# A change to a kernel

A Trainium2 kernel in raw Bass. Each change is traced through the code before it is run; then its result is given, and at the end why.

## The inputs

From the reference program:

~~~python
kernel_name = 'mk_hybrid_d1_jaxref_r8_2d2a67'
~~~

The reference program's inputs, by name, type and shape:

~~~text
L0_attn_a_q: float32 [16, 512, 128]
L0_attn_a_Wq: float32 [128, 128]
L0_attn_a_Wk: float32 [128, 128]
L0_attn_a_Wv: float32 [128, 128]
L0_attn_a_Wo: float32 [128, 128]
L0_attn_a_gamma: float32 [16]
L0_attn_b_norm_weight: float32 [128]
L0_attn_b_Lambda_re: float32 [32]
L0_attn_b_Lambda_im: float32 [32]
L0_attn_b_log_step: float32 [32]
L0_attn_b_B_re: float32 [32, 128]
L0_attn_b_B_im: float32 [32, 128]
L0_attn_b_C_re: float32 [128, 32]
L0_attn_b_C_im: float32 [128, 32]
L0_attn_b_D: float32 [128]
L0_ffn_ln_w: float32 [128]
L0_ffn_ln_b: float32 [128]
L0_ffn_Wqkv: float32 [1536, 128]
L0_ffn_Wout_l: float32 [128, 512]
L0_ffn_rt_q: float32 [1, 128]
L0_ffn_rt_kv: float32 [1, 128]
L0_ffn_gamma: float32 [128]
L0_ffn_Wq: float32 [512, 128]
L0_ffn_Wkv: float32 [1024, 128]
L0_ffn_Wout_h: float32 [128, 512]
L0_ffn_null_kv: float32 [2, 8, 64]
L0_ffn_null_q: float32 [128]
~~~

## The kernel

This version passes the check below. Parts that the changes do not touch are left out, as marked.

~~~python
from contextlib import ExitStack
import numpy as np
import concourse.bass as bass
from concourse import mybir
F32 = mybir.dt.float32
BF16 = mybir.dt.bfloat16
ALU = mybir.AluOpType
ACT = mybir.ActivationFunctionType
AX = mybir.AxisListType.X
P = 128
B, S, E = 16, 512, 128
NT = S // P
T = B * NT
BANK = 512
RH, RD = 16, 8
HEADS = [(u % 4) * 4 + u // 4 for u in range(RH)]
RCOLS = sum(P * (t + 1) for t in range(NT))
RDIAG = [P * t for t in range(NT)]
RREST = [0, 2 * BANK - P, 2 * BANK, BANK]
H, DH, W = 8, 64, 64
HP = H // 2
NQ, NKV = 64, 128
ITERS = 50
FETCH = 9.0 / 8.0
UNITS = 2 * NT
HU = H // 2
# ... lines 27 to 59 left out
def wait(e, sem, v):
    if isinstance(v, int) and v <= 0:
        return
    e.wait_ge(sem, v)
def apart(e):
    e.nop(nofuse=True)
def in_pairs(e, step):
    for i in range(B // 2):
        step(i)
# ... lines 69 to 85 left out
        self.e, self.sem, self.n = e, sem, 0
# ... lines 87 to 90 left out
def stage_rbf(nc, K, A):
    with ExitStack() as ctx:
        sb = lambda n, s, d=F32: ctx.enter_context(nc.sbuf_tensor("r_" + n, s, d))
        ps = lambda n, s, d=F32: ctx.enter_context(nc.psum_tensor("r_" + n, s, d))
        sem = Semaphores(nc, ctx, "r_")
# ... lines 96 to 110 left out
        ot = sb("ot", [P, S])
# ... lines 112 to 119 left out
        s_w = sem("w")
# ... lines 121 to 144 left out
        s_ot = sem("ot")
        s_wo = sem("wo")
        s_xa = sem("xa")
        s_bn = sem("bn")
        USES = 5
# ... lines 150 to 155 left out
        NORMS = 6 * RD
# ... lines 157 to 164 left out
        heads = HEADS
# ... lines 166 to 173 left out
        def _(sp):
            x_d = A["x"].rearrange("(t p) d -> p t d", p=P)
            for q in range(len(XQ) - 1):
                t = slice(XQ[q], XQ[q + 1])
                if q == 1:
                    sp.wait_ge(s_w, 16 * len(K["first"]))
                sp.dma_start(K["x"][:, t, :], x_d[:, t, :]).then_inc(s_x[q], 16)
            sp.wait_ge(s_one, 1)
            for o in range(2):
                for e in range(2):
                    at = NORMS + 3 * (1 - o)
                    sp.dma_start(rows_d[o, at:at + 3, e], ones[:]).then_inc(s_on, 16)
            sp.wait_ge(s_on, 16 * 4)
# ... lines 187 to 191 left out
            def batch(b, par):
                for o in range(2):
                    sp.wait_ge(s_p3, 3 * b + o + 1)
# ... lines 195 to 200 left out
                sp.wait_ge(s_p3, 3 * b + 3)
                for o in range(2):
                    for half in range(2):
                        at = NORMS + 3 * o
# ... lines 205 to 207 left out
                sp.wait_ge(s_wm, MAIN * (b + 1))
                sp.wait_ge(s_wn, SIDE * (b + 1))
                wait(sp, s_dg, PAIRS * (b - 1))
                wait(sp, s_of, PAIRS * (b - 1))
                if b == 0:
# ... lines 213 to 219 left out
                    for c in range(HH // 2):
                        sp.wait_ge(s_early[c], 16 * 4)
# ... lines 222 to 227 left out
                sp.wait_ge(s_ld[par], loaded(b))
            for b in range(B):
                batch(b, b % 2)
                if b == 1:
                    for dst, src in K["later"]:
                        sp.dma_start(dst, src).then_inc(s_late, 16)
            sp.wait_ge(s_late, 16 * len(K["later"]))
        @block.tensor
        def _(pe):
            def use(b, k):
                wait(pe, s_me, USES * b + k)
# ... lines 239 to 281 left out
            def values(b, par, q, piece):
                if piece == 0:
                    pe.wait_ge(s_mv, PAIRS * b + 2 * q + 2)
                    if q == 0:
                        pe.wait_ge(s_me, USES * (b + 1))
                        wait(pe, s_ot, b)
                for t, on in PIECES[piece]:
                    at, n, q0 = (RDIAG[t], P, P * t) if on else (RREST[t], P * t, 0)
# ... lines 290 to 302 left out
            def output(b, done):
                pe.wait_ge(s_ot, b + 1)
                pe.wait_ge(s_me, done)
                wait(pe, s_xa, b)
                for j in range(NT):
                    mm = nc.tensor.matmul(misc[:, j * P:(j + 1) * P], ot[:, j * P:(j + 1) * P], K["wo"][:],
                                          start=True, stop=True)
                mm.then_inc(s_wo, 1)
            pe.wait_ge(s_w, 16 * len(K["first"]))
# ... lines 312 to 331 left out
        def _(act):
            for dst, src in K["first"]:
                act.dma_start(dst, src).then_inc(s_w, 16)
# ... lines 335 to 339 left out
            def squares(b, o):
                act.wait_ge(s_mp, USES * b + 2 + o)
                nc.scalar.activation(sq[:, o, :], misc[:], ACT.Square).then_inc(s_sq, 1)
            def first_part(b, k):
                if k == 3:
                    act.wait_ge(s_mp, USES * b + k + 1)
# ... lines 346 to 351 left out
                nc.scalar.activation(dst, src, ACT.Copy, scale=(None, -2.0, 1.0, 1.0)[k]).then_inc(s_p1, 1)
            def leave_values(b):
                act.wait_ge(s_pv, 4 * (b + 1))
                wait(act, s_wo, b)
                nc.scalar.activation(ot[:], acc[:], ACT.Copy).then_inc(s_ot, 1)
            def leave(b, k):
# ... lines 358 to 362 left out
                act.wait_ge(s_mp, USES * b + k + 1)
                if k == 0:
                    nc.scalar.activation(zt[:], misc[:], ACT.Copy).then_inc(s_me, 1)
                else:
# ... lines 367 to 369 left out
                    nc.scalar.activation(vp[:, b % 2].rearrange("p j g (q c) -> p j g q c", q=4)[:, :, :, :, 0:RD],
                                         misc[:].rearrange("p (j g q d) -> p j g q d", j=NT, g=4, q=4),
                                         ACT.Copy).then_inc(s_me, 1)
            def exps(n, e, cols, ready, done):
                h = heads[2 * (n % PAIRS) + e]
                act.wait_ge(ready, n + 1)
                nc.scalar.activation(pr[:, n % RING, e, cols], dist[:, e, cols], ACT.Exp,
                                     scale=K["negc"][:, h:h + 1]).then_inc(done, 1)
# ... lines 378 to 397 left out
        def _(dve):
# ... lines 399 to 406 left out
            def scaled(tiles, k):
                link(nc.vector.tensor_scalar(rstd[:, tiles], K["mv"][:, tiles, 1], 1e-5, None, ALU.add))
                dve.wait_ge(s_sd, k)
                link(nc.vector.reciprocal(rstd[:, tiles], rstd[:, tiles]))
            def norm(b):
                wait(dve, s_mp, USES * (b - 1) + 1)
# ... lines 413 to 417 left out
            def second_rest(b, k):
                if k in (0, 4):
                    return
                src, first, left = ((misc[:], part[:, k - 1, 0, :], rest[:, k - 1, :]) if k < 3 else
# ... lines 422 to 426 left out
                dve.wait_ge(s_me, USES * b + k + 1)
# ... lines 428 to 430 left out
            def residual(b):
# ... lines 432 to 463 left out
            dve.wait_ge(s_w, 16 * len(K["first"]))
# ... lines 465 to 505 left out
def stage_scores(nc, K, tag):
    with ExitStack() as ctx:
        sb = lambda n, s, d=F32: ctx.enter_context(nc.sbuf_tensor(tag + "s_" + n, s, d))
        ps = lambda n, s, d=F32: ctx.enter_context(nc.psum_tensor(tag + "s_" + n, s, d))
        sem = Semaphores(nc, ctx, tag + "s_")
# ... lines 511 to 513 left out
        tp = ps("tp", [P, 2, BANK])
# ... lines 515 to 558 left out
        def _(act):
            act.wait_ge(s_d, 1)
            nc.scalar.activation(K["rstd"][:], K["rstd"][:], ACT.Sqrt).then_inc(s_a, 1)
            for b in range(B):
                act.wait_ge(s_t, b + 1)
                wait(act, s_s, b - 1)
                nc.scalar.activation(yt[:, b % 2, :], tp[:, b % 2, :], ACT.Copy).then_inc(s_te, 1)
# ... lines 566 to 569 left out
            nc.scalar.activation(K["srow"][:], rows[0:2 * B, :], ACT.Copy).then_inc(s_re, 1)
# ... lines 571 to 581 left out
        def _(pe):
            def turn(b):
                pe.wait_ge(s_y, b + 1)
                wait(pe, s_te, b - 1)
                for j in range(NT):
                    mm = nc.tensor.transpose(tp[:, b % 2, j * P:(j + 1) * P], K["y"][:, b * NT + j, :], K["ident"][:])
                mm.then_inc(s_t, 1)
# ... lines 589 to 592 left out
            turn(0)
            turn(1)
            pe.wait_ge(s_z, 2)
            for b in range(B):
                score(b)
                if b + 2 < B:
                    turn(b + 2)
        work.close()
        sem.end()
def stage_light(nc, K, tag, C=None):
    with ExitStack() as ctx:
        sb = lambda n, s, d=F32: ctx.enter_context(nc.sbuf_tensor(tag + "l_" + n, s, d))
        ps = lambda n, s, d=F32: ctx.enter_context(nc.psum_tensor(tag + "l_" + n, s, d))
        sem = Semaphores(nc, ctx, tag + "l_")
        PW = P + W
        z = sb("z", [P, NT, P])
        xt = sb("xt", [P, S])
        qt = sb("qt", [P, 2, HP, S])
        kt = sb("kt", [P, 2, HP, S])
        vv = sb("vv", [P, 2, NT, 2, 2, 2, DH])
        vs = sb("vs", [P, 2, NT, 2, 2, DH])
        nb = sb("nb", [P, 2, HU])
        sums = sb("sums", [P, 2, HU])
        rs = sb("rs", [P, 2, HU])
        p = sb("p", [P, 2, HU, PW])
        pn = sb("pn", [P, 2, HU * PW])
        pt = sb("pt", [P, 2, HU * PW])
        late = sb("late", [P, 2, 2 * P])
        ot = sb("ot", [P, 2, HP, P])
        ones = sb("ones", [P, W])
        none = sb("none", [P, 2 * W])
        sm = ps("sm", [P, 2, 2, BANK])
        tp = ps("tp", [P, BANK])
        xa = ps("xa", [P, 2, BANK])
        pj = ps("pj", [P, BANK])
        XS, XO = 2 * P, 2 * P
        SCALE = float(DH) ** -0.5
        s_i = sem("i")
# ... lines 631 to 637 stand in the diff
        s_rs = sem("rs")
        s_nm = sem("nm")
        s_t = sem("t")
        s_pt = sem("pt")
        s_pv = sem("pv")
        s_ov = sem("ov")
        s_oe = sem("oe")
        s_w = sem("w")
        s_la = sem("la")
        s_sc = sem("sc")
        s_sk = sem("sk")
        s_sl = sem("sl")
        USES = 1 + 2 * HP + NT
        SEARCH = B - 4
        R2 = 2 * B
        LASTK = 2 * (NKV // 8) + 6
# ... lines 654 to 658 left out
        s_ta = sem("ta")
        s_to = sem("to")
        s_tt = sem("tt")
        s_pd = sem("pd")
        s_cn = sem("cn")
# ... lines 664 to 723 stand in the diff
                            r = slice(64 * e, 64 * e + 64)
                            nc.tensor.matmul(sm[64 * half:64 * half + 64, u % 2, e, 0:2 * PW]
                                             .rearrange("p (h k) -> p h k", h=2)[:, :, P:],
                                             ones[r, :], none[r, :].rearrange("p (h k) -> p h k", h=2),
                                             start=True, stop=True)
                for cc in range(2):
                    c = 2 * g + cc
                    for side in range(2):
                        for e in range(2):
                            r = slice(64 * e, 64 * e + 64)
                            for w in range(2):
                                at = i * P + W * w
                                if side and not (i > 0 if w == 0 else i < NT - 1):
                                    continue
                                k0, kn = (at + W * (2 * w - 1), W) if side else (i * P, P)
                                mm = nc.tensor.matmul(
# ... lines 740 to 747 stand in the diff
                    nc.tensor.transpose(tp[:, k * P:(k + 1) * P], pn[:, u % 2, k * P:(k + 1) * P], K["ident"][:])
                wait(pe, s_oe, n)
                for k in range(HU // 2):
# ... lines 751 to 766 stand in the diff
                        for e in range(2):
                            k = 2 * e + cc
                            nc.tensor.matmul(xa[64 * e:64 * e + 64, r, cc * P:(cc + 1) * P], vv[rows, par, i, cc, g, e, :],
                                             pt[rows, u % 2, k * P:(k + 1) * P], start=cc == 0, stop=False,
                                             skip_group_check=True)
                for half, j in ((0, i - 1), (1, i + 1)):
                    if not 0 <= j < NT:
                        continue
                    for cc in range(2):
                        rows = slice(64 * cc, 64 * cc + 64)
                        for e in range(2):
                            v = vs[rows, par, j, g, e, :] if cc == half else vv[rows, par, j, cc, g, e, :]
                            at = HU * P + e * P + half * W
                            mm = nc.tensor.matmul(xa[64 * e:64 * e + 64, cc, cc * P + half * W:cc * P + half * W + W], v,
# ... lines 781 to 810 stand in the diff
                for j in range(NT):
# ... lines 812 to 844 stand in the diff
                for k in heads:
                    ins = nc.scalar.activation(p[:, u % 2, k, :], sm[:, u % 2, k // 2, k % 2 * PW:(k % 2 + 1) * PW],
                                               ACT.Exp, bias=nb[:, u % 2, k:k + 1], accum_out=sums[:, u % 2, k:k + 1])
                if heads[-1] == HU - 1:
                    ins.then_inc(s_ex, 1)
            def waves(b):
                if b == ANGLES - 1:
                    nc.scalar.activation(C["dt"][:], K["log_step"][:], ACT.Exp).then_inc(s_ca, 1)
                if b == ANGLES + 1:
                    act.wait_ge(s_cn, 1)
                    nc.scalar.activation(C["mag"][:], C["t"][:], ACT.Exp).then_inc(s_ca, 1)
                if b == FRACTIONS - 1:
                    act.wait_ge(s_cn, SINES)
                    nc.scalar.activation(C["sin"][:], C["th"][:], ACT.Sin).then_inc(s_ca, 1)
                    nc.scalar.activation(C["cos"][:], C["n"][:], ACT.Sin).then_inc(s_ca, 1)
                    nc.scalar.preload_act_table_set("natural_log_exp_and_others")
            def route(k):
                act.wait_ge(s_sk, k + 1)
                nc.scalar.activation(K["shift"][:], K["shift"][:], ACT.Exp, accum_out=K["sum"][:]).then_inc(s_sl, 1)
# ... lines 864 to 918 stand in the diff
                g = u % 2
                nc.vector.tensor_tensor(ot[:, u // 2 % 2, 2 * g:2 * g + 2, :],
                                        xa[:, 0, 0:2 * P].rearrange("p (c q) -> p c q", q=P),
                                        late[:, u % 2, :].rearrange("p (c q) -> p c q", q=P), ALU.add).then_inc(s_oe, 1)
            def residual(t):
                dve.wait_ge(s_w, t + 1)
                nc.vector.tensor_tensor(K["x"][:, t, :], K["x"][:, t, :], xa[:, 1, XO:XO + P], ALU.add).then_inc(s_la, 1)
            def route_shift(k):
                wait(dve, s_sc, 2 * k)
                nc.vector.tensor_tensor(K["m"][:], K["smax"][:], K["na"][:], ALU.min).then_inc(s_sc, 1)
                dve.wait_ge(s_sc, 2 * k + 1)
                nc.vector.tensor_scalar(K["shift"][:], K["srow"][:], K["na"][:, 0:1], K["m"][:, 0:1],
                                        ALU.min, ALU.subtract).then_inc(s_sk, 1)
            def route_step(k):
                dve.wait_ge(s_sl, 2 * k + 2)
                nc.vector.scalar_tensor_tensor(K["na"][:], K["lns"][:], K["m"][:, 0:1],
                                               K["router_rows"][0:2 * B, 0:1], ALU.add, ALU.add).then_inc(s_sc, 1)
            def pick(k):
                R = K["router_rows"]
                half = 1 + NQ // 4
                wait(dve, s_tk, k)
                if k == 0:
                    dve.wait_ge(s_sc, 8 * SEARCH)
                    ins = nc.vector.tensor_scalar(picks[:], K["srow"][:], K["na"][:, 0:1], 0.0, ALU.subtract, ALU.min)
                elif k == half:
                    ins = nc.vector.tensor_scalar(some[:], picks[:], 0.0, None, ALU.is_lt)
                elif k == LASTK - 4:
                    ins = nc.vector.tensor_scalar(picks[:], picks[:], 0.0, None, ALU.is_lt)
                elif k == LASTK - 3:
                    ins = nc.vector.scalar_tensor_tensor(picks[:], some[:], R[0:R2, 3:4], picks[:], ALU.max, ALU.min)
                elif k == LASTK - 2:
                    dve.wait_ge(s_to, 1)
                    ins = nc.vector.tensor_tensor_scan(some[:], one[:], picks[:], 0.0, ALU.mult, ALU.add)
                elif k == LASTK - 1:
                    ins = nc.vector.scalar_tensor_tensor(some[:], some[:], R[0:R2, 2:3], picks[:], ALU.subtract, ALU.mult)
                elif k == LASTK:
                    ins = nc.vector.tensor_scalar(some[:], some[:], R[0:R2, 1:2], None, ALU.add)
                elif (k - (k > half)) % 2:
# ... lines 957 to 962 left out
            def constant(k):
# ... lines 964 to 1012 left out
                elif k == 23:
                    ins = v.tensor_scalar(c("bb"), K["b_x2"][:], C["fi"][:, 0:1], None, ALU.mult)
                elif k == 24:
                    ins = v.scalar_tensor_tensor(c("bb"), K["b_x1"][:], C["fr"][:, 0:1], c("bb"), ALU.mult, ALU.add)
                elif k in (25, 26):
                    to, x, f = (("g1", "c_x1", 2.0), ("g2", "c_x2", -2.0))[k - 25]
                    for q in range(P // NP):
                        r = slice(NP * q, NP * (q + 1))
                        ins = v.tensor_scalar(C[to][r, :], K[x][r, :], f * (-1) ** q, None, ALU.mult)
# ... lines 1022 to 1024 left out
                elif k == 28:
                    v.memset(C["cc"][:, 0:1], 1.0)
                    v.memset(C["ss"][:, 0:1], 0.0)
                    v.tensor_copy(c("ck"), c("cos"))
                    ins = v.tensor_copy(c("sk"), c("sin"))
                elif k == 29:
                    ins = v.tensor_scalar(c("dec"), c("dec"), C["mag"][:, 0:1], None, ALU.mult)
                elif k < CONSTANTS - 1:
                    n = 1 << (k - 30) // 3
                    cc, ss, tmp, ck, sk = (C[i] for i in ("cc", "ss", "tmp", "ck", "sk"))
# ... lines 1035 to 1042 left out
                        v.tensor_tensor(c("ck2"), sk[:], sk[:], ALU.mult)
                        ins = v.tensor_tensor(c("sk2"), ck[:], sk[:], ALU.mult)
                    else:
                        v.scalar_tensor_tensor(ck[:], ck[:], ck[:, 0:1], c("ck2"), ALU.mult, ALU.subtract)
                        ins = v.tensor_scalar(sk[:], c("sk2"), 2.0, None, ALU.mult)
# ... lines 1048 to 1081 stand in the diff
            def scaled(b):
                wait(pool, s_pp, USES * (b - 1) + 1)
# ... lines 1084 to 1091 stand in the diff
                for cols, at in ((slice(0, P), 0), (slice(P, PW), HU * P)):
                    w = cols.stop - cols.start
                    ins = nc.gpsimd.tensor_tensor(pn[:, u % 2, at:at + HU * w].rearrange("p (k c) -> p k c", k=HU),
                                                  p[:, u % 2, :, cols], r.broadcast_to([P, HU, w]), ALU.mult)
                ins.then_inc(s_nm, 1)
            scaled(0)
            nc.gpsimd.memset(ones[:], 1.0)
# ... lines 1099 to 1111 stand in the diff
    with ExitStack() as ctx:
        sb = lambda n, s, d=F32: ctx.enter_context(nc.sbuf_tensor(tag + "h_" + n, s, d))
        sem = Semaphores(nc, ctx, tag + "h_")
        GC = NQ + 1 + NKV
        K1 = NKV + 1
# ... lines 1117 to 1122 left out
        kt = sb("kt", [P, 2, HP, K1])
        vv = sb("vv", [P, 2, H, DH])
# ... lines 1125 to 1129 left out
        pt = sb("pt", [P, 2, HP, 2, NQ])
        pz = sb("pz", [HP, 2, 2, HP, NQ])
        ot = sb("ot", [P, 2, HP, NQ])
        hv = sb("hv", [NQ + 1, 2, E])
        st6 = sb("st6", [P, NT, 6])
        W_ = ctx.enter_context(nc.psum_tensor(tag + "h_ps", [P, 2, 4, BANK], F32))
# ... lines 1136 to 1162 left out
        v_s = sem("vs")
        s_out = sem("out")
        SCALE = float(DH) ** -0.5
# ... lines 1166 to 1168 left out
        def _(sp):
# ... lines 1170 to 1173 left out
            if out is not None:
                o_d = out.rearrange("(t p) d -> p t d", p=P)
                for b in range(B):
                    t = slice(NT * b, NT * (b + 1))
                    sp.wait_ge(v_x, b + 1)
                    sp.dma_start(o_d[:, t, :], K["x"][:, t, :]).then_inc(s_out, 16)
                sp.wait_ge(s_out, 16 * B)
            for q in range(4):
                sp.wait_ge(s_pl[q], 16)
        @block.tensor
        def _(pe):
# ... lines 1185 to 1204 left out
            def scores(b, e):
                if b < 2:
                    pe.wait_ge(s_i, b + 1)
                    pe.wait_ge(s_iv, 1)
                pe.wait_ge(a_q, b + 1)
                pe.wait_ge(a_k, b + 1)
                for c in range(HP):
                    mm = nc.tensor.matmul(W_[:, e, c // 2, c % 2 * K1:(c % 2 + 1) * K1],
                                          qp[:, e, 2 * c:2 * c + 2, :].rearrange("p h q -> p (h q)"), kt[:, e, c, :],
                                          start=True, stop=True)
                mm.then_inc(p_r, 1)
            def turn(b, e):
                pe.wait_ge(v_r, 2 * b + 2)
                pe.wait_ge(a_v, b + 1)
                wait(pe, v_x, b - 1)
                nc.tensor.transpose(W_[0:HP, e, 3, 0:P], pr[:, e, :, NKV], K["ident"][:])
                for c in range(HP):
                    mm = nc.tensor.transpose(W_[:, e, 2, c * P:(c + 1) * P], pr[:, e, c, 0:NKV], K["ident"][:])
                mm.then_inc(p_n, 1)
            def values(b, e):
                at = lambda o, c0, c1: W_[64 * o:64 * o + 64, e, 0, c0 * NQ:c1 * NQ]
# ... lines 1226 to 1236 left out
            def output(b, e):
                pe.wait_ge(a_ot, b + 1)
                for c in range(HP):
                    mm = nc.tensor.matmul(W_[0:NQ, e, 3, 0:E], ot[:, e, c, :], K["wout_h"][:, c * E:(c + 1) * E],
                                          start=(c == 0), stop=(c == HP - 1))
                mm.then_inc(p_h, 1)
# ... lines 1243 to 1267 left out
        def _(act):
            def tokens(b, e):
                act.wait_ge(p_g, b + 1)
                wait(act, p_v, b - 1)
                nc.scalar.activation(gx[:, e, :], W_[:, e, 1, 0:GC], ACT.Copy,
                                     scale=K["gam_h"][:, 0:1]).then_inc(a_x, 1)
            def queries(b, e):
# ... lines 1275 to 1280 left out
                nc.scalar.activation(q[64:P, :, 1, :], v[64:P], ACT.Copy).then_inc(a_q, 1)
            def keys(b, e):
                act.wait_ge(p_k, b + 1)
                nc.scalar.activation(kt[:, e, :, 0:NKV], W_[:, e, 0, :].rearrange("p (c k) -> p c k", c=HP),
                                     ACT.Copy).then_inc(a_k, 1)
            def contents(b, e):
                act.wait_ge(p_v, b + 1)
                nc.scalar.activation(vv[:, e], W_[:, e, 3, :].rearrange("p (h d) -> p h d", h=H), ACT.Copy).then_inc(a_v, 1)
            def exps(b, e):
                act.wait_ge(v_m, 2 * b + 2)
                for c in range(HP):
                    ins = nc.scalar.activation(pr[:, e, c, :], W_[:, e, c // 2, c % 2 * K1:(c % 2 + 1) * K1], ACT.Exp,
                                               bias=nb[:, e, c:c + 1], scale=SCALE, accum_out=sums[:, e, c:c + 1])
                ins.then_inc(a_e, 1)
            def turned(b, e):
                act.wait_ge(p_n, b + 1)
                nc.scalar.activation(pt[:, e].rearrange("p c o q -> p (c o q)"), W_[:, e, 2, :], ACT.Copy).then_inc(a_p, 1)
            def values(b, e):
                act.wait_ge(p_o, b + 1)
                nc.scalar.activation(ot[:, e], W_[:, e, 0, 0:HP * NQ].rearrange("p (c q) -> p c q", c=HP),
                                     ACT.Copy).then_inc(a_ot, 1)
# ... lines 1302 to 1314 left out
        def _(pool):
            def scaled(b, e):
                wait(pool, p_g, b - 1)
                t = slice(NT * b, NT * (b + 1))
                nc.gpsimd.tensor_tensor(yb[:, e], K["y"][:, t, :], K["rc"][:, t].unsqueeze(2).broadcast_to([P, NT, P]),
                                        ALU.mult).then_inc(s_y, 1)
# ... lines 1321 to 1327 left out
        def _(dve):
            def onehots(b, e):
                wait(dve, p_g, b - 1)
                place = lambda r: K["place"][:, :, r:r + 1]
# ... lines 1332 to 1334 left out
                nc.vector.tensor_tensor(g[:, e, :, NQ + 1:],
                                        K["iota"][:, NQ + 1:].unsqueeze(1).broadcast_to([P, NT, NKV]),
                                        place(b + B).broadcast_to([P, NT, NKV]), ALU.is_equal).then_inc(s_g, 1)
# ... lines 1338 to 1343 left out
            def maxima(b, e):
                dve.wait_ge(p_r, b + 1)
                nc.vector.tensor_reduce(mx[:, e].rearrange("p (a k) -> p a k", a=2),
                                        W_[:, e, 0:2, 0:2 * K1].rearrange("p a (k c) -> p a k c", k=2),
                                        AX, ALU.max).then_inc(v_m, 1)
                dve.wait_ge(v_m, 2 * b + 1)
                nc.vector.tensor_scalar(nb[:, e], mx[:, e], -SCALE, None, ALU.mult).then_inc(v_m, 1)
            def normalise(b, e):
                dve.wait_ge(a_e, b + 1)
                nc.vector.reciprocal(rs[:, e], sums[:, e]).then_inc(v_r, 1)
                dve.wait_ge(v_r, 2 * b + 1)
                nc.vector.tensor_tensor(pr[:, e], pr[:, e], rs[:, e].unsqueeze(2).broadcast_to([P, HP, K1]),
                                        ALU.mult).then_inc(v_r, 1)
# ... lines 1357 to 1366 left out
            def residual(b, e):
                dve.wait_ge(p_x, b + 1)
                xb = K["x"][:, NT * b:NT * (b + 1), :]
                nc.vector.tensor_tensor(xb, xb, W_[:, e, 2, :].rearrange("p (j d) -> p j d", j=NT), ALU.add).then_inc(v_x, 1)
# ... lines 1371 to 1405 left out
def stage_ssm(nc, K, C):
    with ExitStack() as ctx:
        sb = lambda n, s, d=F32: ctx.enter_context(nc.sbuf_tensor("s_" + n, s, d))
        ps = lambda n, s, d=F32: ctx.enter_context(nc.psum_tensor("s_" + n, s, d))
        sem = Semaphores(nc, ctx, "s_")
# ... lines 1411 to 1433 left out
        tp = ps("tp", [P, 2, BANK])
# ... lines 1435 to 1448 left out
        s_w = sem("w")
# ... lines 1450 to 1471 left out
        def _(dve):
# ... lines 1473 to 1488 left out
            def rotate(q):
                dve.wait_ge(s_x, q + 1)
                wait(dve, s_w, q)
                v.tensor_tensor(t1[:], xx[:, 0, :], C["cc"][:], ALU.mult)
                v.tensor_tensor(t2[:], xx[:, 1, :], C["ss"][:], ALU.mult).then_inc(s_r, 1)
            def scan(q):
                dve.wait_ge(s_w, q + 1)
                v.tensor_tensor_scan(wo[:], C["dec"][:], wi[:], 0.0, ALU.mult, ALU.add).then_inc(s_s, 1)
            def back(q):
# ... lines 1498 to 1500 left out
                v.tensor_tensor(v2[:, q % 2], wo[:], C["ss"][:], ALU.mult).then_inc(s_v, 1)
            def residual(q):
                dve.wait_ge(s_y, q + 1)
                dve.wait_ge(s_h, q + 1)
                xb = K["x"][:, tiles(q), :]
                v.tensor_tensor(xb, xb, yy[:].rearrange("p e (j d) -> p (e j) d", j=NT), ALU.add).then_inc(s_o, 1)
# ... lines 1507 to 1556 left out
        def _(act):
# ... lines 1558 to 1561 left out
            a(bbt[:], xx[:, 0, 0:P], ACT.Copy).then_inc(s_bt, 1)
# ... lines 1563 to 1576 left out
            def leave(q):
                act.wait_ge(s_t, q + 1)
                wait(act, s_y, q - UT + 1)
                a(ut[:, q % UT], tp[:], ACT.Copy, scale=K["norm_w"][:, 0:1]).then_inc(s_te, 1)
# ... lines 1581 to 1583 left out
            def leave_result(q, e):
                act.wait_ge(s_yt, 2 * q + e + 1)
                wait(act, s_sc, 2 * q + e - 1)
                a(yt[:, e], ty[:], ACT.Copy).then_inc(s_ye, 1)
# ... lines 1588 to 1613 left out
            a(K["srow"][:], srow[0:2 * B, :], ACT.Copy).then_inc(s_re, 1)
# ... lines 1615 to 1629 left out
        def _(pe):
            nc.tensor.transpose(xx[:, 0, 0:P], C["bb"][:], K["ident"][:]).then_inc(s_b, 1)
            def turn(q):
                pe.wait_ge(s_un, q + 1)
                wait(pe, s_te, q)
                for e in range(2):
                    for j in range(NT):
                        mm = nc.tensor.transpose(tp[:, e, j * P:(j + 1) * P], un[:, q % 2, NT * e + j, :], K["ident"][:])
                mm.then_inc(s_t, 1)
# ... lines 1639 to 1648 left out
            def outputs(q):
                pe.wait_ge(s_v, q + 1)
                wait(pe, s_o, q)
                for w, g in ((v1, C["g1"]), (v2, C["g2"])):
                    for j in range(NT):
                        for e in range(2):
                            r, at = slice(64 * e, 64 * e + 64), slice(j * P, (j + 1) * P)
                            nc.tensor.matmul(yy[:, e, at], w[r, q % 2, at], g[r, :], start=w is v1 and j == 0, stop=False,
                                             skip_group_check=True)
                for j in range(NT):
                    for e in range(2):
                        at = slice(j * P, (j + 1) * P)
# ... lines 1661 to 1692 left out
def program(nc, A, out):
    with ExitStack() as ctx:
        sb = lambda n, s, d=F32: ctx.enter_context(nc.sbuf_tensor("k_" + n, s, d))
        K = {"x": sb("x", [P, T, E]), "mv": sb("mv", [P, T, 2])}
# ... lines 1697 to 1729 left out
        K["place"] = sb("place", [P, NT, 2 * B])
# ... lines 1731 to 1734 left out
        C = {n: sb("c_" + n, [P, 1]) for n in ("dt", "mag", "th", "n", "sin", "cos", "t", "lr", "li", "den",
# ... lines 1736 to 1796 left out
~~~

## The check

Each version is built for the chip and then run in the instruction-level simulator with its race detector on. The run must end, and the outputs must be finite and agree with the reference within bounds. A version can fail by a data race, a semaphore race, a deadlock, NaN or inf, wrong values, a read of memory that it has not written, or a refusal by the build. The simulator fills memory that was never written with NaN and refuses most reads of bytes that still belong to an earlier tile.

## Change 1, to the kernel above

~~~diff
--- before.py
+++ after.py
@@ -631,7 +631,7 @@
         s_z = sem("z")
         s_pp = sem("pp")
         s_pe = sem("pe")
-        s_vs = sem("vs")
+        s_vs = [sem("vs0"), sem("vs1")]
         s_sm = sem("sm")
         s_nb = sem("nb")
         s_ex = sem("ex")
@@ -664,60 +664,59 @@
         s_ca = sem("ca")
         ANGLES, FRACTIONS, SINES = 1, 4, 11
         CONSTANTS = 31 + 3 * 9
-        EARLY = (0, 2, 4, 5, 7, 8, 10, 11)
-        LATE = (1, 3, None, 6, None, 9, None, 12)
         work = ctx.enter_context(ExitStack())
         block = work.enter_context(nc.Block())
-        def near(b, par, u, k):
-            v = u + k
-            if v < 0:
-                return b - 1, 1 - par, v + UNITS
-            if v >= UNITS:
-                return b + 1, 1 - par, v - UNITS
-            return b, par, v
-        def exists(b, u, k):
-            return not (isinstance(b, int) and (b * UNITS + u + k < 0 or b * UNITS + u + k >= B * UNITS))
+        def place(n):
+            return n // UNITS, n // UNITS % 2, n % UNITS
         def bank(b, k):
-            return (pj[:], tp[:], xa[:, 0, :], xa[:, 1, :])[k % 4 if isinstance(b, int) and b == 0 else 0]
+            if b == 0:
+                return (pj[:], tp[:], xa[:, 0, :], xa[:, 1, :])[k % 4]
+            return tp[:] if k == 0 else pj[:]
         @block.sync
         def _(sp):
             def batch(b, par):
-                sp.wait_ge(s_pe, USES * (b + 1))
-                apart(sp)
                 wait(sp, s_pv, UNITS * (b - 1))
-                apart(sp)
-                sp.dma_start(vs[0:64, par], vv[64:P, par, :, 0]).then_inc(s_vs, 16)
-                sp.dma_start(vs[64:P, par], vv[0:64, par, :, 1]).then_inc(s_vs, 16)
-                sp.wait_ge(s_vs, 32 * (b + 1))
-                apart(sp)
-            in_pairs(sp, lambda i: [batch(2 * i + e, e) for e in range(2)])
+                for h in range(2):
+                    j = slice(2 * h, 2 * h + 2)
+                    sp.wait_ge(s_pe, USES * (b + 1) - 2 + 2 * h)
+                    sp.dma_start(vs[0:64, par, j], vv[64:P, par, j, 0]).then_inc(s_vs[h], 16)
+                    sp.dma_start(vs[64:P, par, j], vv[0:64, par, j, 1]).then_inc(s_vs[h], 16)
+                for h in range(2):
+                    sp.wait_ge(s_vs[h], 32 * (b + 1))
+            for b in range(B):
+                batch(b, b % 2)
             sp.wait_ge(s_tk, LASTK + 1)
             sp.dma_start(K["place_d"][:], some[0:B, :]).then_inc(s_pd, 16)
             sp.wait_ge(s_pd, 16)
         @block.tensor
         def _(pe):
-            def use(b, par, k):
-                first = isinstance(b, int) and b == 0
+            def use(b, k):
                 at = bank(b, k)
-                wait(pe, s_pe, max(k - 3, min(k, 1)) if first else USES * b + k)
+                if b == 0:
+                    wait(pe, s_pe, max(k - 3, min(k, 1)))
+                elif k:
+                    pe.wait_ge(s_pe, USES * b + k)
+                else:
+                    wait(pe, s_pt, UNITS * (b - 1))
+                    pe.wait_ge(s_pe, USES * (b - 1) + 10)
                 if k == 0:
                     pe.wait_ge(s_z, b + 1)
                     for j in range(NT):
                         mm = nc.tensor.transpose(at[:, j * P:(j + 1) * P], z[:, j, :], K["ident"][:])
                 elif k <= 2 * HP:
-                    mm = nc.tensor.matmul(at, K["wqkv"][:, (k - 1) * P:k * P], xt[:], start=True, stop=True)
+                    c = (k - 1) // 2 + (k - 1) % 2 * HP
+                    mm = nc.tensor.matmul(at, K["wqkv"][:, c * P:(c + 1) * P], xt[:], start=True, stop=True)
                 else:
                     j = k - 1 - 2 * HP
                     mm = nc.tensor.matmul(at, xt[:, j * P:(j + 1) * P], K["wqkv"][:, 2 * H * DH:3 * H * DH],
                                           start=True, stop=True)
                 mm.then_inc(s_pp, 1)
-            def scores(b, par, u):
-                n = UNITS * b + u
+            def scores(n):
+                b, par, u = place(n)
                 i, g = u // 2, u % 2
                 if u < 2:
-                    pe.wait_ge(s_pe, USES * b + 1 + HP + 2 * (u + 1))
+                    pe.wait_ge(s_pe, USES * b + 5 + 4 * u)
                 wait(pe, s_ex, n - 1)
-                apart(pe)
                 for half, there in ((0, i > 0), (1, i < NT - 1)):
                     if not there:
                         for e in range(2):
@@ -740,8 +739,10 @@
                                     sm[64 * w:64 * w + 64, u % 2, e, cc * PW + P * side:cc * PW + P * side + kn],
                                     qt[r, par, c, at:at + W], kt[r, par, c, k0:k0 + kn], start=True, stop=True)
                 mm.then_inc(s_sm, 1)
-            def turn(b, par, u):
-                n = UNITS * b + u
+            def turn(n):
+                b, par, u = place(n)
+                if u == 0 and b + 1 < B:
+                    pe.wait_ge(s_pe, USES * (b + 1) + 1)
                 pe.wait_ge(s_nm, n + 1)
                 wait(pe, s_pt, n)
                 for k in range(HU):
@@ -751,16 +752,15 @@
                     mm = nc.tensor.transpose(xa[:, 0, XS + k * P:XS + (k + 1) * P],
                                              pn[:, u % 2, (HU + k) * P:(HU + k + 1) * P], K["ident"][:])
                 mm.then_inc(s_t, 1)
-            def values(b, par, u):
-                n = UNITS * b + u
+            def values(n):
+                b, par, u = place(n)
                 i, g = u // 2, u % 2
-                if u == 0:
-                    pe.wait_ge(s_vs, 32 * (b + 1))
+                if u % 2 == 0 and u < 4:
+                    pe.wait_ge(s_vs[u // 2], 32 * (b + 1))
                 if u % 2 == 0:
                     wait(pe, s_la, NT * b + i)
                 wait(pe, s_oe, n)
                 pe.wait_ge(s_pt, n + 1)
-                apart(pe)
                 for cc in range(2):
                     for r in range(2):
                         rows = slice(64 * r, 64 * r + 64)
@@ -781,30 +781,46 @@
                                                   pt[rows, u % 2, at:at + W], start=False, stop=True,
                                                   skip_group_check=True)
                 mm.then_inc(s_pv, 1)
-            def output(t, tpar):
-                pe.wait_ge(s_oe, 2 * t + 2)
-                for c in range(HP):
-                    mm = nc.tensor.matmul(xa[:, 1, XO:XO + P], ot[:, tpar, c, :], K["wout_l"][:, c * P:(c + 1) * P],
+            def output(t, half):
+                if half == 0:
+                    pe.wait_ge(s_oe, 2 * t + 2)
+                for c in (2 * half, 2 * half + 1):
+                    mm = nc.tensor.matmul(xa[:, 1, XO:XO + P], ot[:, t % 2, c, :], K["wout_l"][:, c * P:(c + 1) * P],
                                           start=(c == 0), stop=(c == HP - 1))
-                mm.then_inc(s_w, 1)
-            for k in range(USES):
-                use(0, 0, k)
+                if half == 1:
+                    mm.then_inc(s_w, 1)
+            for k in range(1 + 2 * HP):
+                use(0, k)
             pe.wait_ge(s_i, 1)
-            scores(0, 0, 0)
-            scores(0, 0, 1)
-            def slot(b, par, u):
-                last = isinstance(b, int) and b == B - 1
-                if exists(b, u, 2):
-                    scores(*near(b, par, u, 2))
-                if exists(b, u, -1):
-                    values(*near(b, par, u, -1))
-                if not last:
-                    use(b + 1, 1 - par, EARLY[u])
-                turn(b, par, u)
-                if u % 2 == 0 and exists(b, u, -2):
-                    output(NT * b + u // 2 - 1, (u // 2 - 1) % 2)
-                if LATE[u] is not None and not last:
-                    use(b + 1, 1 - par, LATE[u])
+            scores(0)
+            scores(1)
+            for k in range(1 + 2 * HP, USES):
+                use(0, k)
+            use(1, 0)
+            scores(2)
+            scores(3)
+            def step(t):
+                b, i = t // NT, t % NT
+                more = b + 1 < B
+                if more:
+                    use(b + 1, 3 * i + 1)
+                turn(2 * t)
+                if t:
+                    output(t - 1, 0)
+                if more:
+                    use(b + 1, 3 * i + 2)
+                if t:
+                    output(t - 1, 1)
+                turn(2 * t + 1)
+                if more:
+                    use(b + 1, 3 * i + 3)
+                if i == NT - 1 and b + 2 < B:
+                    use(b + 2, 0)
+                values(2 * t)
+                if t + 2 < T:
+                    scores(2 * t + 4)
+                    scores(2 * t + 5)
+                values(2 * t + 1)
             def places():
                 pe.wait_ge(s_tk, LASTK + 1)
                 pe.wait_ge(s_pe, USES * B)
@@ -812,33 +828,36 @@
                     mm = nc.tensor.transpose(pj[:, j * R2:(j + 1) * R2], some[:, j * P:(j + 1) * P],
                                              K["ident"][0:R2, 0:R2])
                 mm.then_inc(s_tt, 1)
-            in_pairs(pe, lambda i: [slot(2 * i + e, e, u) for e in range(2) for u in range(UNITS)])
+            for t in range(T):
+                step(t)
             places()
-            values(B - 1, 1, UNITS - 1)
+            output(T - 1, 0)
             output(T - 1, 1)
         @block.scalar
         def _(act):
-            def leave(b, par, k):
+            def leave(b, k):
+                par = b % 2
                 act.wait_ge(s_pp, USES * b + k + 1)
                 at = bank(b, k)
                 if k == 0:
                     ins = nc.scalar.activation(xt[:], at, ACT.Identity, scale=K["ln_w"][:, 0:1],
                                                bias=K["ln_b"][:, 0:1])
-                elif k <= HP:
-                    ins = nc.scalar.activation(qt[:, par, k - 1, :], at, ACT.Copy, scale=SCALE)
                 elif k <= 2 * HP:
-                    ins = nc.scalar.activation(kt[:, par, k - 1 - HP, :], at, ACT.Copy)
+                    if k % 2:
+                        ins = nc.scalar.activation(qt[:, par, k // 2, :], at, ACT.Copy, scale=SCALE)
+                    else:
+                        ins = nc.scalar.activation(kt[:, par, k // 2 - 1, :], at, ACT.Copy)
                 else:
                     ins = nc.scalar.activation(vv[:, par, k - 1 - 2 * HP].rearrange("p c g e d -> p c g (e d)"),
                                                at.rearrange("p (g c d) -> p c g d", g=2, c=2), ACT.Copy)
                 ins.then_inc(s_pe, 1)
-            def leave_late(b, par, u):
-                n = UNITS * b + u
+            def leave_late(n):
+                u = n % UNITS
                 act.wait_ge(s_pv, n + 1)
                 wait(act, s_oe, n - 1)
                 nc.scalar.activation(late[:, u % 2, :], xa[:, 1, 0:2 * P], ACT.Copy).then_inc(s_ov, 1)
-            def exps(b, par, u, heads):
-                n = UNITS * b + u
+            def exps(n, heads):
+                u = n % UNITS
                 if heads[0] == 0:
                     act.wait_ge(s_nb, n + 1)
                     wait(act, s_nm, n - 1)
@@ -864,55 +883,72 @@
                 act.wait_ge(s_sl, 2 * k + 1)
                 nc.scalar.activation(K["lns"][:], K["sum"][:], ACT.Ln).then_inc(s_sl, 1)
             nc.scalar.preload_act_table_set("natural_log_exp_and_others")
-            for k in range(USES):
-                leave(0, 0, k)
-            exps(0, 0, 0, (0, 1, 2, 3))
-            def slot(b, par, u):
-                last = isinstance(b, int) and b == B - 1
-                if u == 0 and exists(b, u, -1):
-                    leave(b, par, LATE[-1])
-                elif LATE[u - 1] is not None and u and not last:
-                    leave(b + 1, 1 - par, LATE[u - 1])
-                if exists(b, u, 1):
-                    exps(*near(b, par, u, 1), (0, 1))
-                if exists(b, u, -1):
-                    leave_late(*near(b, par, u, -1))
-                if exists(b, u, 1):
-                    exps(*near(b, par, u, 1), (2, 3))
-                if not last:
-                    leave(b + 1, 1 - par, EARLY[u])
-                if b < SEARCH and u % 2 == 0:
-                    route(4 * b + u // 2)
-                if C and u == 2 and b < FRACTIONS:
-                    waves(b)
-                if b == SEARCH and u == 0:
+            for k in range(1 + 2 * HP):
+                leave(0, k)
+            exps(0, (0, 1, 2, 3))
+            leave(0, 9)
+            leave(0, 10)
+            exps(1, (0, 1, 2, 3))
+            leave(0, 11)
+            leave(0, 12)
+            leave(1, 0)
+            def step(t):
+                b, i = t // NT, t % NT
+                more = b + 1 < B
+                soon = t + 1 < T
+                if soon:
+                    exps(2 * t + 2, (0,))
+                if t:
+                    leave_late(2 * t - 1)
+                if t == NT * SEARCH:
                     act.wait_ge(s_tk, 1)
                     nc.scalar.activation(picks[:], picks[:], ACT.Exp).then_inc(s_ta, 1)
-            in_pairs(act, lambda i: [slot(2 * i + e, e, u) for e in range(2) for u in range(UNITS)])
+                if soon:
+                    exps(2 * t + 2, (1, 2))
+                if more:
+                    leave(b + 1, 3 * i + 1)
+                if soon:
+                    exps(2 * t + 2, (3,))
+                    exps(2 * t + 3, (0, 1))
+                if more:
+                    leave(b + 1, 3 * i + 2)
+                if soon:
+                    exps(2 * t + 3, (2, 3))
+                if more:
+                    leave(b + 1, 3 * i + 3)
+                if i == NT - 1 and b + 2 < B:
+                    leave(b + 2, 0)
+                leave_late(2 * t)
+                if t < NT * SEARCH:
+                    route(t)
+                if C and i == 1 and b < FRACTIONS:
+                    waves(b)
+            for t in range(T):
+                step(t)
+            leave_late(2 * T - 1)
             act.wait_ge(s_tt, 1)
             nc.scalar.activation(K["place"][:], pj[:, 0:NT * R2].rearrange("p (j r) -> p j r", j=NT), ACT.Copy)
-            leave_late(B - 1, 1, UNITS - 1)
         @block.vector
         def _(dve):
-            def maxima(b, par, u):
-                n = UNITS * b + u
+            def maxima(n):
+                b, par, u = place(n)
                 dve.wait_ge(s_sm, n + 1)
                 wait(dve, s_ex, n - 1)
                 nc.vector.tensor_reduce(nb[:, u % 2, :], sm[:, u % 2, :, 0:2 * PW].rearrange("p a (k c) -> p a k c", k=2),
                                         AX, ALU.max, negate=True).then_inc(s_nb, 1)
-            def reciprocals(b, par, u):
-                n = UNITS * b + u
+            def reciprocals(n):
+                b, par, u = place(n)
                 dve.wait_ge(s_ex, n + 1)
                 wait(dve, s_nm, n - 1)
                 nc.vector.reciprocal(rs[:, u % 2, :], sums[:, u % 2, :]).then_inc(s_rs, 1)
-            def leave_turned(b, par, u):
-                n = UNITS * b + u
+            def leave_turned(n):
+                b, par, u = place(n)
                 dve.wait_ge(s_t, n + 1)
                 wait(dve, s_pv, n - 1)
                 nc.vector.tensor_copy(pt[:, u % 2, 0:HU * P], tp[:])
                 nc.vector.tensor_copy(pt[:, u % 2, HU * P:], xa[:, 0, XS:XS + 2 * P]).then_inc(s_pt, 1)
-            def leave_values(b, par, u):
-                n = UNITS * b + u
+            def leave_values(n):
+                b, par, u = place(n)
                 dve.wait_ge(s_ov, n + 1)
                 if u % 2 == 0:
                     wait(dve, s_w, NT * b + u // 2 - 1)
@@ -1048,34 +1084,51 @@
                 else:
                     ins = v.tensor_scalar(C["ss"][:], C["ss"][:], sign[:, 1:2], None, ALU.mult)
                 ins.then_inc(s_cn, 1)
-            maxima(0, 0, 0)
-            maxima(0, 0, 1)
-            reciprocals(0, 0, 0)
-            def slot(b, par, u):
-                if b < SEARCH:
-                    if u % 2 == 0:
-                        route_shift(4 * b + u // 2)
-                    else:
-                        route_step(4 * b + u // 2)
-                if exists(b, u, 2):
-                    maxima(*near(b, par, u, 2))
-                if exists(b, u, -1):
-                    leave_values(*near(b, par, u, -1))
-                if exists(b, u, 1):
-                    reciprocals(*near(b, par, u, 1))
-                leave_turned(b, par, u)
-                if u % 2 == 0 and exists(b, u, -2):
-                    residual(NT * b + u // 2 - 1)
-                n = UNITS * (b - SEARCH) + u
-                if n >= 0:
-                    for k in range(3 * n // 2, min(3 * (n + 1) // 2, LASTK + 1)):
-                        pick(k)
-                if C and ANGLES <= b < FRACTIONS and (b - ANGLES) * UNITS + u < SINES:
-                    constant((b - ANGLES) * UNITS + u)
-                if C and b >= FRACTIONS and (b - FRACTIONS) * UNITS + u < CONSTANTS - SINES:
-                    constant(SINES + (b - FRACTIONS) * UNITS + u)
-            in_pairs(dve, lambda i: [slot(2 * i + e, e, u) for e in range(2) for u in range(UNITS)])
-            leave_values(B - 1, 1, UNITS - 1)
+            maxima(0)
+            maxima(1)
+            reciprocals(0)
+            reciprocals(1)
+            def step(t):
+                soon = t + 1 < T
+                first = 3 * (t - NT * SEARCH)
+                finding = 0 <= first <= LASTK
+                if soon:
+                    maxima(2 * t + 2)
+                    maxima(2 * t + 3)
+                if 0 < t <= NT * SEARCH:
+                    route_step(t - 1)
+                if t:
+                    leave_values(2 * t - 1)
+                if t < NT * SEARCH:
+                    route_shift(t)
+                if finding:
+                    pick(first)
+                leave_turned(2 * t)
+                if soon:
+                    reciprocals(2 * t + 2)
+                if t:
+                    residual(t - 1)
+                if finding:
+                    pick(first + 1)
+                leave_turned(2 * t + 1)
+                if soon:
+                    reciprocals(2 * t + 3)
+                if finding:
+                    pick(first + 2)
+                k = 2 * (t - NT * ANGLES)
+                if C and NT * ANGLES <= t < NT * FRACTIONS and k < SINES:
+                    constant(k)
+                    if k + 1 < SINES:
+                        constant(k + 1)
+                k = SINES + 2 * (t - NT * FRACTIONS)
+                if C and t >= NT * FRACTIONS and k < CONSTANTS:
+                    constant(k)
+                    if k + 1 < CONSTANTS:
+                        constant(k + 1)
+                leave_values(2 * t)
+            for t in range(T):
+                step(t)
+            leave_values(2 * T - 1)
             residual(T - 1)
         @block.gpsimd
         def _(pool):
@@ -1084,8 +1137,8 @@
                 t = bass.ds(b * NT, NT)
                 nc.gpsimd.tensor_tensor(z[:], K["y"][:, t, :],
                                         K["r2"][:, t].unsqueeze(2).broadcast_to([P, NT, P]), ALU.mult).then_inc(s_z, 1)
-            def normalise(b, par, u):
-                n = UNITS * b + u
+            def normalise(n):
+                u = n % UNITS
                 pool.wait_ge(s_rs, n + 1)
                 wait(pool, s_t, n - 1)
                 r = rs[:, u % 2, :].unsqueeze(2)
@@ -1099,13 +1152,14 @@
             nc.gpsimd.memset(one[:], 1.0).then_inc(s_to, 1)
             nc.gpsimd.memset(none[:], -1e9 / DH).then_inc(s_i, 1)
             scaled(1)
-            normalise(0, 0, 0)
-            def slot(b, par, u):
-                if exists(b, u, 1):
-                    normalise(*near(b, par, u, 1))
-                if u == 5 and not (isinstance(b, int) and b >= B - 2):
-                    scaled(b + 2)
-            in_pairs(pool, lambda i: [slot(2 * i + e, e, u) for e in range(2) for u in range(UNITS)])
+            normalise(0)
+            normalise(1)
+            for t in range(T):
+                if t + 1 < T:
+                    normalise(2 * t + 2)
+                    normalise(2 * t + 3)
+                if t % NT == 1 and t // NT + 2 < B:
+                    scaled(t // NT + 2)
         work.close()
         sem.end()
 def stage_heavy(nc, K, tag, stats, out=None):
~~~

### Trace

1. The hunks in order.
 - Semaphores: `s_vs` becomes a list of two.
 - Helpers: `EARLY`, `LATE`, `near` and `exists` go. `place(n)` is new. For b>0, `bank` gives `tp` for k=0 and `pj` otherwise.
 - sync: the vv→vs copies are split by tile half h, on `s_vs[h]`.
 - `use`: new waits for k=0, and query and key chunks are interleaved.
 - `scores`, `turn`, `values`: indexed by n. `turn` gains an `s_pe` wait, and `values` waits on `s_vs[u // 2]`.
 - `output` is split in two halves. The PE order becomes `step(t)`, two units per trip.
 - scalar: `leave` follows the interleaving, with a new `step(t)`.
 - vector: new `step(t)`, with picks and constants regrouped.
 - gpsimd: `normalise` runs two units ahead, `scaled` at `t % NT == 1`.

2. Constants: HP=4, NT=4, UNITS=8, USES=1+8+4=13, HU=4, T=64, LASTK=2*16+6=38, SEARCH=12.

3. Interleaved projections. `c = (k - 1) // 2 + (k - 1) % 2 * HP` gives k=1→0, k=2→4, k=3→1, k=8→7. `leave` sends odd k to `qt[k // 2]` and even k to `kt[k // 2 - 1]`: k=1→qt0, k=2→kt0, k=7→qt3, k=8→kt3. `scores(0)` needs chunks 0 and 1 and waits for `USES * b + 5 + 4 * u` = 5, which is leaves 0..4. `scores(1)` waits for 9. Both match.

4. Bank reuse by `use`. Is `tp` free when `use(1,0)` writes it? In batch 0, k=9 is the last k in `tp` (9%4=1), and the wait `USES * (b - 1) + 10` = 10 covers leave(0,9). `use(1,1)` writes `pj`, last used by k=12, and waits for 14. For b=3, `s_pt` ≥ 16 covers every turn through n=15. The added wait in `turn(0)`, `s_pe` ≥ 14, covers leave(1,0)'s read of `tp` and the batch 0 reads of `xa`. These places hold.

5. The vs copies. For b=0, h=0 the wait is 13-2=11, which is leaves 0..10, so vv tiles 0 and 1 are written. For h=1 it is 13. Source and destination are both [64, 2, 2, 2, 64]. Each half semaphore gets 32 per batch and is waited in full before the next batch issues. `values` at u=0 reads neighbour j=1 (half 0). At u=2 it reads j=0 and 2, after the wait on `s_vs[1]`. At b=2 the wait `s_pv` ≥ 8 closes batch 0's reads of the same parity. The Trainium skill warns that two DMAs sharing one semaphore only mean something at the full count; the full 32 is what is waited for.

6. Prologue, by value. `use(0,0..8)`, `scores(0)`, `scores(1)`, `use(0,9..12)`. `use(1,0)` needs `s_z` ≥ 2, and `scaled(1)` needs only `s_pp` ≥ 1. `scores(2)` needs `s_ex` ≥ 1 and `scores(3)` needs 2. ACT runs exps(0), leaves 9 and 10, exps(1), leaves 11 and 12, leave(1,0), and no earlier PE item waits for a later one. DVE runs maxima(0), maxima(1), reciprocals(0), reciprocals(1). Pool runs normalise(0) and normalise(1), giving `s_nm` = 2. The prologue completes.

7. PE `step(0)`. `use(1,1)` passes at `s_pe` = 14. `turn(0)` needs `s_nm` ≥ 1, and its other waits have value 0, which `wait` skips through `v <= 0`. `use(1,2)` waits for 15, leave(1,1). On ACT that follows exps(2) heads 0..2, which need `s_nb` ≥ 3 and `s_nm` ≥ 1; both arrive. Next comes `turn(2 * t + 1)`, that is `turn(1)`.

8. Can `turn(1)` finish where it now stands? The first waits are `s_nm` ≥ 2 and `wait(pe, s_pt, n)` = 1, and DVE's leave_turned(0) supplies the latter. After the `tp` transposes stands an untouched line, `wait(pe, s_oe, n)`, ahead of `for k in range(HU // 2):` and the transposes into `xa[:, 0, XS + ...]`. It lies between two hunks and is in force with n=1, so PE waits for `s_oe` ≥ 1.

9. Who raises `s_oe`? The add ending `ALU.add).then_inc(s_oe, 1)` in `leave_values`, one per unit, so the first is leave_values(0). That begins with `dve.wait_ge(s_ov, n + 1)` = 1. `s_ov` comes from ACT's `leave_late(0)`, which begins with `act.wait_ge(s_pv, n + 1)` = 1. `s_pv` comes from `mm.then_inc(s_pv, 1)` at the end of `values(0)`. In `step(0)`, `values(2 * t)` stands after `turn(2 * t + 1)`. PE is in order for waits, so `values(0)` cannot issue past the waiting `turn(1)`.

10. Could the cycle be broken from another side? DVE step 0 has a second block: leave_values(0) follows `leave_turned(1)`, which waits for `s_t` ≥ 2, the increment on the last instruction of `turn(1)`. ACT's leave_late(0) follows leave(1,3), whose `s_pp` comes from `use(1,3)`, also after `turn(1)`. No other printed line raises `s_oe`. The ring is turn(1) → s_oe → leave_values(0) → s_ov → leave_late(0) → s_pv → values(0) → turn(1).

11. Check against the old order. The old slot ran `values` of unit u-1 before `turn(b, par, u)`, so `s_oe` ≥ n asked for a unit already issued. The new order puts two turns before the first of their values, so the same wait now asks for a later one. On even units it still holds: `turn(2)` needs `s_oe` ≥ 2, and values(1) precedes it.

12. Remaining places. Picks: first = 0, 3, .., 36, so the last pick is 38 = LASTK. `pick(0)` waits for `s_sc` ≥ 96, after `route_step(47)` at t=48. Constants: 0..10 from t=4, two per trip, then 11..57 from t=16. Both counts fit. pn and p reuse: normalise(2) waits for `s_t` ≥ 1, exps(2) for `s_nm` ≥ 1. These close.

13. Does something fail earlier? The new operands keep their engines and memories: PE writes PSUM, Pool touches only SBUF, and no tile is added. The accesses before `turn(1)` are ordered by the waits in steps 4 to 7. The forecast is a hang in stage_light's first trip, certain on every schedule, with PE at `s_oe` ≥ 1, DVE at `s_t` ≥ 2 and ACT behind `use(1,3)`.

Verdict before the run: it deadlocks (chance of passing: 3 in 100).

### Result

The version deadlocked.

~~~text
DeadlockException: Deadlock detected!
simulate(): machine quiescent with 20 timeline(s) still parked — deadlock:
  Core 0: PE waits for DVE, DVE waits for PE.
  Core 0: PE is stuck at I-8862 (Matmult, kernel.py:752): f1l_oe (Sem164) is 0 and must be >= 1. DVE I-16750 (TensorTensor, kernel.py:956) would add 1, but comes 4 instructions after I-16744, where DVE is stuck; 127 more instructions would add to
~~~

## Trying a fix

Steps 8 to 10 found this fault. The message's PE Matmult I-8862 is the `xa` transpose of `turn(1)`, whose `f1l_oe` must be >= 1; DVE's TensorTensor I-16750 is the add of `leave_values(0)`, four instructions behind `leave_turned(1)` at I-16744. The message is cut after that.

~~~diff
--- before.py
+++ after.py
@@ -748,5 +748,5 @@
                 for k in range(HU):
                     nc.tensor.transpose(tp[:, k * P:(k + 1) * P], pn[:, u % 2, k * P:(k + 1) * P], K["ident"][:])
-                wait(pe, s_oe, n)
+                wait(pe, s_oe, n - n % 2)
                 for k in range(HU // 2):
                     mm = nc.tensor.transpose(xa[:, 0, XS + k * P:XS + (k + 1) * P],
@@ -761,5 +761,5 @@
                     wait(pe, s_la, NT * b + i)
                 wait(pe, s_oe, n)
-                pe.wait_ge(s_pt, n + 1)
+                pe.wait_ge(s_pt, n + 2 - n % 2)
                 for cc in range(2):
                     for r in range(2):
~~~

Before `turn(2 * t + 1)` the last issued values are 2t-1, and `s_oe` >= 2t covers their reads of `xa`, so the ring opens. `values(2 * t)` now also waits for `leave_turned(2 * t + 1)`, which still reads bank 0 of `xa`; on DVE that precedes `leave_values(2 * t)`, so no new ring forms. The risk left is a fault that the first-trip hang hid, perhaps in the left-out waits of `constant` or `pick`. Chance of passing: 85 in 100.

The patched version passed the check.

The run confirms that no deadlock, race or wrong value is left in the simulator; the patched version was not run on a chip. `n - n % 2` cures the ring. The second hunk keeps `values(2 * t)` out of bank 0 of `xa` until `leave_turned(2 * t + 1)` has copied from it. The Trainium skill's page on PSUM gives the reason: a TensorE write and a VectorE read of one bank and quadrant at the same time collide, even at disjoint columns. No run was made with only the first hunk, so no run shows whether the check would have caught the missing wait.

## Why change 1 failed

The rule, from code and message, is that a wait cannot be met by work queued behind it on the same engine, nor by work on another engine that itself depends on work queued behind it. Here the add that raises `s_oe` is on DVE, and it depends on `values(0)`, which stands behind `turn(1)` on PE.

Before the change, `values` of unit n-1 was issued before the turn of unit n, so `wait(pe, s_oe, n)` could be met. It also kept PE from writing bank 0 of `xa` while DVE still read it.

A chip would be expected to hang too (not run): the Trainium skill's page on debugging hangs lists an unsatisfiable set of semaphore waits as a cause of hangs.

The trace in hindsight. Steps 8 to 10 decided it, and the run of the change bears them out.

Step 7 has one slip: of `turn(0)` it says "its other waits have value 0". `turn(0)` also waits for `s_pe` >= `USES * (b + 1) + 1` = 14, as step 4 had noted; that is met by `leave(1, 0)`, so the finding stands.

These counts recompute as written: `s_pt` 16, `s_vs` 32, picks to 38, constants to 57. The deadlocked run did not reach those later trips; the patched version carries the same regrouping and passed.

To carry over. When a schedule is reordered, re-evaluate each kept wait in the untouched lines with real indices, and check that what meets it does not depend, directly or through other engines, on work queued behind the wait on its own engine.
